# A change to a kernel

A Trainium2 kernel in raw Bass. Each change is traced through the code before it is run; then its result is given, and at the end why.

## The inputs

The reference program's inputs, by name, type and shape:

~~~text
x: float32 [16, 100, 512]
cond_1024: float32 [16, 512]
ctx_1024: float32 [16, 722, 512]
L0_xcond_W_mod: float32 [512, 3072]
L0_xcond_b_mod: float32 [3072]
L0_xcond_W_qkv: float32 [512, 1536]
L0_xcond_b_qkv: float32 [1536]
L0_xcond_W_proj: float32 [512, 512]
L0_xcond_b_proj: float32 [512]
L0_xcond_W_qc: float32 [512, 512]
L0_xcond_b_qc: float32 [512]
L0_xcond_W_kvc: float32 [512, 1024]
L0_xcond_b_kvc: float32 [1024]
L0_xcond_W_cproj: float32 [512, 512]
L0_xcond_b_cproj: float32 [512]
L0_xcond_W_mlp1: float32 [512, 2048]
L0_xcond_b_mlp1: float32 [2048]
L0_xcond_W_mlp2: float32 [2048, 512]
L0_xcond_b_mlp2: float32 [512]
~~~

## The kernel

This version passes the check below. Parts that the changes do not touch are left out, as marked.

~~~python
from contextlib import ExitStack
import concourse.bass as bass
from concourse import mybir
F32 = mybir.dt.float32
F32R = mybir.dt.float32r
I32 = mybir.dt.int32
ALU = mybir.AluOpType
ACT = mybir.ActivationFunctionType
AX = mybir.AxisListType
P = 128
B, N, D = 16, 100, 512
S = 722
NH, HD = 16, 32
MLP = 4 * D
FC = D // P
MC = MLP // P
GROUP_BATCHES = 4
GROUPS = B // GROUP_BATCHES
GT = GROUP_BATCHES * N
# ... lines 20 to 28 left out
for _name, _n in (("mod", 24), ("qk", 8), ("v", 4), ("proj", 4), ("qc", 4), ("kc", 4), ("vc", 4),
                  ("cproj", 4), ("mlp1", 16), ("mlp2", 4)):
    BIAS_OF[_name] = slice(_at, _at + _n)
# ... lines 32 to 42 left out
        before = base + SEED_STEPS + 3 * r
# ... lines 44 to 49 left out
def newton_rsqrt(pool, consts, sem, base, mean_var, var_eps, guess, work, neg_mean):
    def after(n):
        wait_apart(pool, consts, sem, base + n)
# ... lines 53 to 62 left out
def wait_apart(eng, consts, sem, value):
    if not isinstance(value, int):
        value = eng.snap(eng.to_reg(value))
    eng.wait_ge(consts, 48)
    eng.wait_ge(sem, value)
def product3(pe, out, lhs_hi, lhs_lo, rhs_hi, rhs_lo, chunks):
    for c in range(chunks):
        pe.matmul(out, lhs_hi(c), rhs_hi(c), start=(c == 0), stop=False)
        pe.matmul(out, lhs_hi(c), rhs_lo(c), start=False, stop=False)
        last = pe.matmul(out, lhs_lo(c), rhs_hi(c), start=False, stop=(c == chunks - 1))
    return last
class Shared:
    def __init__(self, nc, ctx):
        def sb(name, shape, dt=F32):
            return ctx.enter_context(nc.sbuf_tensor(name, shape, dt))
# ... lines 78 to 84 left out
        self.raw = sb("raw_weights", [P, 2, FC, 512])[:]
        self.consts = ctx.enter_context(nc.semaphore("consts"))
# ... lines 87 to 90 left out
def self_attention_stage(nc, sh, dram):
    GJ = GROUP_BATCHES
# ... lines 93 to 95 left out
    with ExitStack() as ctx:
        def sb(name, shape, dt=F32):
            return ctx.enter_context(nc.sbuf_tensor(name, shape, dt))
        def sem(name):
            return ctx.enter_context(nc.semaphore(name))
        bank = ctx.enter_context(nc.psum_tensor("bank1", [P, 8, 512], F32))
# ... lines 102 to 116 left out
        xm = sb("xm", [P, FC, GT])
# ... lines 118 to 128 left out
        a_hi = sb("a_hi", [P, FC, GT], F32R)
        a_lo = sb("a_lo", [P, FC, GT], F32R)
# ... lines 131 to 143 left out
        x_turned, xm_ready, x_split = sem("x_turned"), sem("xm_ready"), sem("x_split")
# ... lines 145 to 150 left out
        x1_turned, xn_back, xn_hi, xn_lo = (sem(n) for n in ("x1_turned", "xn_back", "xn_hi", "xn_lo"))
# ... lines 152 to 161 left out
        def groups(eng, front, body):
            front(0)
            with eng.Fori(0, GROUPS - 1) as g:
                body(g)
            body(GROUPS - 1, last=True)
        block = ctx.enter_context(nc.Block())
        @block.sync
        def _(sp):
            sp.dma_start(sh.bias, dram["bias_cols"]).then_inc(sh.consts, 16)
            sp.dma_start(sh.ident, dram["ident"]).then_inc(sh.consts, 16)
            sp.dma_start(sh.cond, dram["cond_t"]).then_inc(sh.consts, 16)
            def load_mod(m):
                if m >= 2:
                    sp.wait_ge(mod_mm, m - 1)
                sp.dma_start(sh.raw[:, m % 2], dram["w_mod"][:, :, m * 512:(m + 1) * 512]).then_inc(mod_landed[m % 2], 16)
            def load_weight(k):
                kind, q = chunks[k]
                raw, _, _ = weight(k)
                sp.dma_start(raw, dram["w_" + kind][:, :, q * 512:(q + 1) * 512]).then_inc(w_landed[k], 16)
# ... lines 181 to 187 left out
            for q in (1, 0):
                sp.wait_ge(mod_mm, 3 - q)
                sp.dma_start(sh.raw[:, q], dram["w_kvc"][:, :, q * 512:(q + 1) * 512]).then_inc(sh.kv_landed[q], 16)
            with sp.Fori(0, GROUPS) as g:
                wait_apart(sp, sh.consts, x1_stored, 16 * g)
                sp.wait_ge(x1_turned, GJ * g)
                sp.dma_start(xt[:], dram["x_t"][:, :, bass.ds(g * GT, GT)]).then_inc(xt_landed, 16)
                sp.wait_ge(x1_ready, FC * g + FC)
                sp.dma_start(dram["x1"][:, :, bass.ds(g * GT, GT)], xt[:]).then_inc(x1_stored, 16)
                sp.wait_ge(q_split, 2 * FC * g + 2 * FC)
                sp.dma_start(dram["q_hi"].rearrange("(f p) t -> p f t", p=P)[:, :, bass.ds(g * GT, GT)],
                             q_hi.bitcast(F32)).then_inc(q_stored, 16)
                sp.dma_start(dram["q_lo"].rearrange("(f p) t -> p f t", p=P)[:, :, bass.ds(g * GT, GT)],
                             q_lo.bitcast(F32)).then_inc(q_stored, 16)
            sp.wait_ge(x1_stored, 16 * GROUPS)
            sp.wait_ge(q_stored, 32 * GROUPS)
        @block.tensor
        def _(pe):
            def modulation(m):
# ... lines 207 to 209 left out
                for f in range(4):
                    for c in range(FC):
                        mm = pe.matmul(bank[:, m % 2, f * B:(f + 1) * B], sh.raw[:, m % 2, c, f * P:(f + 1) * P],
                                       sh.silu[:, c, :], start=(c == 0), stop=(c == FC - 1))
                mm.then_inc(mod_mm, 1)
            def turn_x(g, js, first=False):
                for j in js:
# ... lines 217 to 220 left out
                    if j >= 2:
                        pe.wait_ge(xm_ready, GJ * g + j - 1)
# ... lines 223 to 234 left out
            def body(g, last=False):
# ... lines 236 to 240 left out
                def product_qk(n):
# ... lines 242 to 245 left out
                    fs = slice(qk_tile(n) * P, (qk_tile(n) + 1) * P)
# ... lines 247 to 291 left out
                def project(c):
# ... lines 293 to 296 left out
                    for f in range(FC):
                        out, fs = bank[:, f, 0:GT], slice(f * P, (f + 1) * P)
                        pe.matmul(out, w_hi["proj"][:, c, fs], a_hi[:, c, :], start=(c == 0), stop=False)
                        pe.matmul(out, w_hi["proj"][:, c, fs], a_lo[:, c, :], start=False, stop=False)
                        mm = pe.matmul(out, w_lo["proj"][:, c, fs], a_hi[:, c, :], start=False, stop=(c == FC - 1))
# ... lines 302 to 304 left out
                pe.wait_ge(xm_ready, GJ * g + GJ)
# ... lines 306 to 330 left out
                if not last:
# ... lines 332 to 339 left out
                if not last:
                    turn_x(g + 1, (2, 3))
                for j in range(GJ):
# ... lines 343 to 350 left out
                    mm.then_inc(xn_back, 1)
                for f in range(FC):
                    if f == 0:
                        pe.wait_ge(xn_lo, GJ * g + GJ)
                    product3(pe, bank[:, f, 0:GT],
                             lambda c: w_hi["qc"][:, c, f * P:(f + 1) * P], lambda c: w_lo["qc"][:, c, f * P:(f + 1) * P],
                             lambda c: a_hi[:, c, :], lambda c: a_lo[:, c, :], FC).then_inc(q_mm, 1)
            groups(pe, front, body)
        @block.scalar
        def _(act):
            act.wait_ge(sh.consts, 48)
            act.activation(sh.silu, sh.cond, ACT.Silu).then_inc(silu_done, 1)
            def round_weights(ks):
                for k in ks:
                    raw, hi, _ = weight(k)
                    act.wait_ge(w_landed[k], 16)
                    act.activation(hi, raw, ACT.Copy).then_inc(w_hi_done, 1)
# ... lines 368 to 372 left out
            def modulate(g):
                for j in range(GJ):
# ... lines 375 to 378 left out
                    for f in range(FC):
                        last = act.activation(xm[:, f, j * N:(j + 1) * N], bank[:, 6 + j % 2, f * N:(f + 1) * N],
                                              ACT.Identity, bias=gp[:, f, j:j + 1], scale=gp[:, 4 + f, j:j + 1])
                    last.then_inc(xm_ready, 1)
            def body(g, last=False):
# ... lines 384 to 421 left out
                if not last:
                    modulate(g + 1)
                for j in range(GJ):
                    act.wait_ge(xn_back, GJ * g + j + 1)
                    act.activation(a_hi[:, :, j * N:(j + 1) * N],
# ... lines 427 to 434 left out
        def _(dve):
            dve.wait_ge(sh.consts, 48)
# ... lines 437 to 442 left out
            def split_weights(ks):
                for k in ks:
                    raw, hi, lo = weight(k)
                    dve.wait_ge(w_hi_done, k + 1)
                    dve.tensor_tensor(lo, raw, hi.bitcast(F32), ALU.subtract).then_inc(w_lo_done, 1)
# ... lines 448 to 450 left out
            def rstd_of_x(g):
                wait_apart(dve, sh.consts, st_a, GJ * g + GJ)
# ... lines 453 to 456 left out
            def normalise_x(g, js):
                dve.wait_ge(rstd_done_a, RSQRT_STEPS * g + RSQRT_STEPS)
                for j in js:
                    dve.tensor_scalar(x_tok[:, j, :], x_tok[:, j, :], mean_var_a[:, j, 0:1], rstd_a[:, j:j + 1],
                                      ALU.subtract, ALU.mult).then_inc(ln_a, 1)
            def split_x(g):
                for j in range(GJ):
                    sl = slice(j * N, (j + 1) * N)
                    dve.wait_ge(xm_ready, GJ * g + j + 1)
                    if j == 0:
                        dve.wait_ge(qk_mm, 2 * FC * g)
                    dve.tensor_copy(x_hi[:, :, sl], xm[:, :, sl]).then_inc(x_split, 1)
                    dve.wait_ge(x_split, 2 * GJ * g + 2 * j + 1)
                    dve.tensor_tensor(x_lo[:, :, sl], xm[:, :, sl], x_hi[:, :, sl].bitcast(F32),
                                      ALU.subtract).then_inc(x_split, 1)
# ... lines 472 to 488 left out
            def body(g, last=False):
# ... lines 490 to 492 left out
                def soften(u):
# ... lines 494 to 498 left out
                    dve.tensor_tensor(prob[u % 2][:].rearrange("p (b h) k -> p b h k", b=2), s,
                                      top[:, u % 2, :].rearrange("p (b h) -> p b h", b=2).unsqueeze(3).to_broadcast([N, 2, 4, N]),
                                      ALU.subtract).then_inc(sub_done, 1)
# ... lines 502 to 512 left out
                def split_att(f):
# ... lines 514 to 516 left out
                    dve.tensor_copy(a_hi[:, f, :], att_t[:]).then_inc(att_split, 1)
                    dve.wait_ge(att_split, 2 * FC * g + 2 * f + 1)
                    dve.tensor_tensor(a_lo[:, f, :], att_t[:], a_hi[:, f, :].bitcast(F32), ALU.subtract).then_inc(att_split, 1)
                for u in range(UNITS):
# ... lines 521 to 525 left out
                    if not last:
# ... lines 527 to 544 left out
                wait_apart(dve, sh.consts, st_b, GJ * g + GJ)
# ... lines 546 to 550 left out
                def lo_back(j):
                    sl = slice(j * N, (j + 1) * N)
                    dve.wait_ge(xn_hi, GJ * g + j + 1)
                    dve.tensor_tensor(a_lo[:, :, sl], bank[:, 4 + j % 2, 0:GT].rearrange("p (f t) -> p f t", f=FC),
                                      a_hi[:, :, sl].bitcast(F32), ALU.subtract).then_inc(xn_lo, 1)
                for j in range(GJ):
                    if j >= 2:
                        dve.wait_ge(xn_back, GJ * g + j - 1)
                    dve.tensor_scalar(xn[j % 2][:], bank[0:N, j, :], mean_var_b[:, j, 0:1], rstd_b[:, j:j + 1],
                                      ALU.subtract, ALU.mult).then_inc(ln_b, 1)
# ... lines 561 to 563 left out
                if not last:
                    split_x(g + 1)
                for f in range(FC):
# ... lines 567 to 569 left out
                    dve.tensor_tensor(q_lo[:, f, :], q32[f % 2][:], q_hi[:, f, :].bitcast(F32), ALU.subtract).then_inc(q_split, 1)
            groups(dve, front, body)
        @block.gpsimd
        def _(pool):
            pool.memset(v[:, :, :, HD:HD + 1], 1.0).then_inc(ones_set, 1)
            def load_x(g):
                pool.dma_start(x_tok[:], dram["x_tok"][:, bass.ds(g * GJ, GJ), :]).then_inc(x_landed, 16)
            def copy_modulation(g):
                pool.tensor_copy(gp[:], sh.mod[:, 0:8, bass.ds(g * GJ, GJ)]).then_inc(gp_ready, 1)
# ... lines 579 to 583 left out
            def body(g, last=False):
                wait_apart(pool, sh.consts, gated_done, FC * g)
                pool.tensor_copy(gate[:, 0:4, :], sh.mod[:, 8:12, bass.ds(g * GJ, GJ)]).then_inc(gate_ready, 1)
                pool.tensor_copy(gate[:, 4:8, :], sh.gate_bias[:, 0:4, bass.ds(g * GJ, GJ)]).then_inc(gate_ready, 1)
                if not last:
                    wait_apart(pool, sh.consts, x_turned, GJ * g + GJ)
                    load_x(g + 1)
                    wait_apart(pool, sh.consts, xm_ready, GJ * g + GJ)
                    copy_modulation(g + 1)
            groups(pool, front, body)
def cross_attention_stage(nc, sh, dram):
    TILES = [(t * P, min(P, S - t * P)) for t in range((S + P - 1) // P)]
    CT = len(TILES)
    HALF = S // 2
# ... lines 598 to 613 left out
    def done(seq, b, x):
        at = seq.index(x)
        if isinstance(b, int) and b < 0:
            return len([y for y in seq[:at + 1] if y not in OWN])
        if isinstance(b, int) and b == B - 1:
# ... lines 619 to 626 left out
    with ExitStack() as ctx:
        def sb(name, shape, dt=F32):
            return ctx.enter_context(nc.sbuf_tensor(name, shape, dt))
        def sem(name):
            return ctx.enter_context(nc.semaphore(name))
        bank = ctx.enter_context(nc.psum_tensor("bank2", [P, 8, 512], F32))
# ... lines 633 to 674 left out
        def steps(eng, step, modulation=None):
# ... lines 676 to 679 left out
            with eng.Fori(1, B - 2) as b:
                step(b)
            step(B - 2, last_ln=True)
            step(B - 1, last_ln=True, last=True)
        def own(b, last, x):
            if x in OWN:
                return not is_first(b)
            return not last
        def big_before(b, s, last):
            if s > 0:
                return [(b, x) for x in ENDS[s - 1] if x[0] != "T" and own(b, last, x)]
            return [] if is_first(b) else [(b - 1, x) for x in ENDS[NH - 1]]
        def turned_now(b, s, last):
            return [x for x in ENDS[s] if x[0] == "T" and own(b, last, x)]
        def is_first(b):
            return isinstance(b, int) and b < 0
        def is_int(b, n):
            return isinstance(b, int) and b == n
# ... lines 698 to 701 left out
        def _(sp):
            def load_ctx(m, t):
                at, n = TILES[t]
                sp.dma_start(c_raw[0:n, t, :], dram["ctx"][bass.ds(m, 1), at:at + n, :].rearrange("b s d -> (b s) d")
                             ).then_inc(ctx_landed[t], 16)
            def load_q(b, half):
                hs = slice(8 * half, 8 * half + 8)
                for i, name in enumerate(("q_hi", "q_hi", "q_lo")):
                    sp.dma_start(q_stack[i * HD:(i + 1) * HD, hs, :].bitcast(F32),
                                 dram[name].rearrange("(h d) t -> d h t", d=HD)[:, hs, bass.ds(b * N, N)]
                                 ).then_inc(q_landed[half], 16)
            def stack_k(f):
                for r in range(4):
                    rows = slice(r * HD, (r + 1) * HD)
# ... lines 716 to 718 left out
            def step(b, last_ln=False, last=False):
# ... lines 720 to 727 left out
                if not first:
                    wait_apart(sp, sh.consts, lo_done, splits_done(b, "K2b"))
# ... lines 730 to 734 left out
                    if not is_int(b, 0):
                        sp.wait_ge(att_ready, b)
                        sp.dma_start(dram["att"][:, bass.ds(b - 1, 1), :].rearrange("p b d -> p (b d)"), att[:]
                                     ).then_inc(att_stored, 16)
                if not last:
# ... lines 740 to 745 left out
            def load_modulation():
                sp.wait_ge(mod_mm, 1)
                sp.dma_start(sh.raw[:, 0], dram["w_mod"][:, :, 5 * 512:6 * 512]).then_inc(mod_landed[0], 16)
                sp.wait_ge(mod_mm, 2)
                sp.dma_start(sh.raw[:, 1], dram["w_cproj"]).then_inc(mod_landed[1], 16)
            for t in range(CT):
                load_ctx(0, t)
            for q in range(2):
                sp.wait_ge(w_lo_done, q + 1)
                sp.dma_start(sh.raw[:, q], dram["w_mod"][:, :, (3 + q) * 512:(4 + q) * 512]).then_inc(mod_landed[q], 16)
# ... lines 756 to 761 left out
        def _(pe):
            pe.wait_ge(w_lo_done, 2)
            pe.wait_ge(cleared, 3)
            def bank_freed(b, x):
                if x[0] == "T":
                    if x != "T0":
                        pe.wait_ge(lo_done, splits_done(b, f"T{int(x[1]) - 1}"))
                    elif not is_first(b) and not is_int(b, 0):
# ... lines 770 to 779 left out
            def piece(b, x):
# ... lines 781 to 787 left out
                elif x[0] == "V":
# ... lines 789 to 848 left out
            def step(b, last_ln=False, last=False):
                for s in range(NH):
                    if not is_first(b):
# ... lines 852 to 854 left out
                        elif not is_int(b, 0):
# ... lines 856 to 858 left out
                    for x in SLOTS[s]:
                        if own(b, last, x):
# ... lines 861 to 865 left out
                    elif s == 0 and not is_int(b, 0):
                        weigh(b - 1, 3)
            def modulation():
                for m in range(3):
# ... lines 870 to 872 left out
                    for f in range(4):
                        for c in range(FC):
                            mm = pe.matmul(bank[:, OUT + m % 2, f * B:(f + 1) * B], sh.raw[:, m % 2, c, f * P:(f + 1) * P],
# ... lines 876 to 883 left out
        def _(act):
            for q in range(2):
                act.wait_ge(sh.kv_landed[q], 16)
                act.activation(wkv_hi[:, :, q * 512:(q + 1) * 512], sh.raw[:, q], ACT.Copy).then_inc(w_hi_done, 1)
            def take(b, x):
# ... lines 889 to 894 left out
                elif x[0] == "V":
# ... lines 896 to 922 left out
            def step(b, last_ln=False, last=False):
                for s in range(NH):
                    for its_step, x in big_before(b, s, last):
                        take(its_step, x)
                    if not is_first(b):
                        if s >= 1:
                            copy_probs(b, s - 1)
                        elif not is_int(b, 0):
                            copy_probs(b - 1, NH - 1)
                    for x in turned_now(b, s, last):
# ... lines 933 to 939 left out
        def _(dve):
            for q in range(2):
                sl = slice(q * 512, (q + 1) * 512)
                dve.wait_ge(w_hi_done, q + 1)
                dve.tensor_tensor(wkv_lo[:, :, sl], sh.raw[:, q], wkv_hi[:, :, sl].bitcast(F32), ALU.subtract).then_inc(w_lo_done, 1)
# ... lines 945 to 949 left out
            def ln_seed(m):
                dve.wait_ge(st_done, CT * (m + 1))
                if not is_int(m, 0):
                    wait_apart(dve, sh.consts, ctx_normed, CT * m)
# ... lines 954 to 958 left out
            def take(b, x):
# ... lines 960 to 963 left out
                if x[0] == "T":
                    at, n = TILES[int(x[1])]
                    dve.tensor_tensor(c_lo[:, :, at:at + n], src.rearrange("p (c s) -> p c s", c=FC)[:, :, 0:n],
                                      c_hi[:, :, at:at + n].bitcast(F32), ALU.subtract).then_inc(lo_done, 1)
                else:
                    f, half = int(x[1]), "ab".index(x[2])
                    sl = slice(half * HALF, (half + 1) * HALF)
                    dve.scalar_tensor_tensor(out=k_lo[:, f % 2, sl], in0=src[:, half:half + HALF], scalar=sh.b("kc", f),
                                             in1=k_hi[:, f % 2, sl].bitcast(F32), op0=ALU.add, op1=ALU.subtract
# ... lines 973 to 982 left out
            def invert_totals(b, half):
                hs = slice(8 * half, 8 * half + 8)
# ... lines 985 to 997 left out
            def step(b, last_ln=False, last=False):
                for s in range(NH):
# ... lines 1000 to 1004 left out
                    for its_step, x in big_before(b, s, last):
                        take(its_step, x)
                    if not is_first(b):
                        if s >= 1:
                            copy_probs(b, s - 1)
                        elif again:
# ... lines 1011 to 1015 left out
                    for x in turned_now(b, s, last):
# ... lines 1017 to 1045 left out
        def _(pool):
# ... lines 1047 to 1049 left out
            def normalise_ctx(m):
                wait_apart(pool, sh.consts, seed_done, SEED_STEPS * (m + 1))
                newton_rsqrt(pool, sh.consts, newton_done, NEWTON_STEPS * m, mean_var[:], var_eps[:], rstd[:],
                             newton_work[:], neg_mean[:])
                pool.wait_ge(newton_done, NEWTON_STEPS * (m + 1))
                for t, (at, n) in enumerate(TILES):
                    if not is_int(m, 0):
                        wait_apart(pool, sh.consts, piece_mm, pieces_done(m - 2, f"T{t}"))
                    pool.tensor_scalar(c_norm[0:n, t, :], c_raw[0:n, t, :], neg_mean[0:n, t:t + 1], rstd[0:n, t:t + 1],
                                       ALU.add, ALU.mult).then_inc(ctx_normed, 1)
            def move_v(b, half):
                pool.wait_ge(v_copied, CT * (b + 1))
                if not is_int(b, 0):
                    wait_apart(pool, sh.consts, pv_mm, 4 * (b - 1) + 2 * half + 2)
                pool.tensor_copy(v_now[:, :, 256 * half:256 * half + 256], v_next[:, :, 256 * half:256 * half + 256]
                                 ).then_inc(v_moved[half], 1)
            def step(b, last_ln=False, last=False):
                if not is_first(b):
                    move_v(b, 1)
                if not last_ln:
                    normalise_ctx(b + 2)
                if not last:
                    move_v(b + 1, 0)
            normalise_ctx(0)
            steps(pool, step)
def mlp_stage(nc, sh, dram):
    GJ = GROUP_BATCHES
    PAIRS = GROUPS // 2
    HB = 2
    AHEAD = 4
    quarters = [("w_mlp1", q) for q in range(4)] + [("w_mlp2", q) for q in (3, 2, 1, 0)]
    with ExitStack() as ctx:
        def sb(name, shape, dt=F32):
            return ctx.enter_context(nc.sbuf_tensor(name, shape, dt))
        def sem(name):
            return ctx.enter_context(nc.semaphore(name))
        bank = ctx.enter_context(nc.psum_tensor("bank3", [P, 8, 512], F32))
        wc_hi, wc_lo = sb("wc_hi", [P, FC, D], F32R), sb("wc_lo", [P, FC, D], F32R)
        w1_hi = sb("w1_hi", [P, FC, MLP], F32R)
        with ExitStack() as place:
            w1_raw = place.enter_context(nc.sbuf_tensor("w1_raw", [P, FC, MLP], F32))
        w1_lo = sb("w1_lo", [P, FC, MLP], F32R)
        a_tok = [sb("a_tok", [N, GJ, D])[:]]
        a_hi, a_lo = [sb("a_hi3", [P, FC, GT], F32R)[:]], [sb("a_lo3", [P, FC, GT], F32R)[:]]
        xt, xm = [sb("xt3", [P, FC, GT])[:]], [sb("xm3", [P, FC, GT])[:]]
# ... lines 1095 to 1103 stand in the diff
        w2_hi = sb("w2_hi", [P, MC, D], F32R)
# ... lines 1105 to 1110 stand in the diff
        h_lo = [sb(f"h_lo{i}", [P, GT], F32R) for i in range(HB)]
        gp = sb("gp3", [P, 2, 8, GJ])
        gp2 = sb("gp3_gate", [P, 8, GJ])
        stats, mean_var = sb("stats3", [N, 2, GJ, 6]), sb("mean_var3", [N, 2, GJ, 2])
        var_eps, half_bits = sb("var_eps3", [N, 2, GJ]), sb("half_bits3", [N, 2, GJ], I32)
        rstd, newton_work = sb("rstd3", [N, 2, GJ]), sb("newton_work3", [N, GJ])
        w1_landed = [sem(f"w1_landed{i}") for i in range(2)]
        w2_landed = [sem(f"w2_landed{i}") for i in range(4)]
        w_hi_done, w_lo_done, c_hi_done, c_split, gp_ready = (
            sem(n) for n in ("w_hi_done3", "w_lo_done3", "c_hi_done3", "c_split", "gp_ready3"))
        a_landed, x1_landed = ([sem(f"{n}{i}") for i in range(2)] for n in ("a_landed", "x1_landed"))
        x2_stored, xm_stored = ([sem(f"{n}{i}") for i in range(2)] for n in ("x2_stored", "xm_stored"))
# ... lines 1123 to 1129 stand in the diff
        gp2_ready = sem("gp2_ready")
        def quarter(k):
            name, q = quarters[k]
            if name == "w_mlp1":
                return (w[:, :, q * 512:(q + 1) * 512] for w in (w1_raw, w1_hi, w1_lo))
            return (w[:, 4 * q:4 * q + 4, :] for w in (w2_raw, w2_hi, w2_lo))
        block = ctx.enter_context(nc.Block())
        @block.sync
        def _(sp):
            def load_quarter(k):
                name, q = quarters[k]
                raw, _, _ = quarter(k)
                if name == "w_mlp1":
                    if k >= 2:
                        sp.wait_ge(w_hi_done, k - 1)
                    sp.dma_start(raw, dram[name][:, :, q * 512:(q + 1) * 512]
                                 ).then_inc(w1_landed[k % 2], 16)
                else:
# ... lines 1148 to 1162 stand in the diff
                    sp.wait_ge(xn_back, GJ * (g - 1))
                sp.dma_start(a_tok[i], dram["att"][:, g * GJ:(g + 1) * GJ, :]).then_inc(a_landed[i], 16)
                if i == 1:
                    for s in (g - 1, g):
                        if g >= 2:
                            sp.wait_ge(x2_stored[s % 2], 16)
                        sp.dma_start(xt[s % 2], dram["x1"][:, :, s * GT:(s + 1) * GT]).then_inc(x1_landed[s % 2], 16)
                    if g == 1:
                        for k in range(4):
# ... lines 1172 to 1185 stand in the diff
                sp.dma_start(xt[0], dram["x2"][:, :, g * GT:(g + 1) * GT]).then_inc(x2_landed, 16)
                sp.wait_ge(y_ready, FC * g + FC)
                sp.dma_start(dram["out"][:, :, g * GT:(g + 1) * GT], xt[0]).then_inc(out_stored, 16)
            sp.wait_ge(out_stored, 16 * GROUPS)
        @block.tensor
        def _(pe):
            pe.wait_ge(c_split, 1)
            with pe.Fori(0, PAIRS) as p:
                for i in range(2):
                    g = 2 * p + i
                    for j in range(GJ):
                        if j == 0:
                            pe.wait_ge(a_landed[i], 16 * p + 16)
                            pe.wait_ge(normed, 2 * GJ * p)
                            pe.wait_ge(xm_ready, 2 * GJ * p)
                        if j >= 2:
                            pe.wait_ge(a_added, GJ * g + j - 1)
                        for f in range(FC):
                            mm = pe.transpose(bank[:, 4 * i + j % 2, f * N:(f + 1) * N], a_tok[i][:, j, f * P:(f + 1) * P],
                                              sh.ident[0:N, 0:N])
                        mm.then_inc(a_turned, 1)
                for i in range(2):
                    g = 2 * p + i
                    for f in range(FC):
                        if f == 0:
                            pe.wait_ge(a_split, 2 * GJ * g + 2 * GJ)
                            pe.wait_ge(a_added, GJ * g + GJ)
                        product3(pe, bank[:, 4 * i + f, 0:GT],
                                 lambda c: wc_hi[:, c, f * P:(f + 1) * P], lambda c: wc_lo[:, c, f * P:(f + 1) * P],
                                 lambda c: a_hi[i][:, c, :], lambda c: a_lo[i][:, c, :], FC).then_inc(c_mm, 1)
                for i in range(2):
                    g = 2 * p + i
                    for j in range(GJ):
                        if j == 0:
                            pe.wait_ge(x2_ready, FC * g + FC)
                        for f in range(FC):
                            mm = pe.transpose(bank[0:N, 4 * i + j, f * P:(f + 1) * P], xt[i][:, f, j * N:(j + 1) * N], sh.ident)
                        mm.then_inc(x2_turned, 1)
                for i in range(2):
                    g = 2 * p + i
                    for j in range(GJ):
                        pe.wait_ge(normed, GJ * g + max(j + 1, 4))
                        if j >= 2:
                            pe.wait_ge(xm_ready, GJ * g + j - 1)
                        for f in range(FC):
                            mm = pe.transpose(bank[:, 4 * i + 2 + j % 2, f * N:(f + 1) * N], a_tok[i][:, j, f * P:(f + 1) * P],
                                              sh.ident[0:N, 0:N])
                        mm.then_inc(xn_back, 1)
            pe.wait_ge(w_lo_done, 4)
            pe.wait_ge(normed, GJ * GROUPS)
            pe.wait_ge(xm_ready, GJ * GROUPS)
            with pe.Fori(0, PAIRS) as p:
                for i in range(2):
# ... lines 1239 to 1245 stand in the diff
                        product3(pe, bank[:, 4 + c % 4, 0:GT],
                                 lambda k: w1_hi[:, k, c * P:(c + 1) * P], lambda k: w1_lo[:, k, c * P:(c + 1) * P],
                                 lambda k: m_hi[i][:, k, :], lambda k: m_lo[i][:, k, :], FC).then_inc(h_mm, 1)
                    def output(c):
                        pe.wait_ge(h_split, 2 * MC * g + 2 * c + 2)
                        if c == 0:
                            pe.wait_ge(w_lo_done, len(quarters))
                            pe.wait_ge(gated_done, FC * g)
                        for f in range(FC):
                            out = bank[:, f, 0:GT]
                            fs = slice(f * P, (f + 1) * P)
                            pe.matmul(out, w2_hi[:, c, fs], h_hi[c % HB][:], start=(c == 0), stop=False)
                            pe.matmul(out, w2_lo[:, c, fs], h_hi[c % HB][:], start=False, stop=False)
                            mm = pe.matmul(out, w2_hi[:, c, fs], h_lo[c % HB][:], start=False, stop=(c == MC - 1))
                        mm.then_inc(y_mm, 1)
                    for c in range(AHEAD):
                        hidden(c)
                    for c in range(MC):
                        output(c)
                        if c + AHEAD < MC:
                            hidden(c + AHEAD)
        @block.scalar
        def _(act):
            act.activation(wc_hi[:], sh.raw[:, 1], ACT.Copy).then_inc(c_hi_done, 1)
            with act.Fori(0, PAIRS) as p:
                for i in range(2):
                    g = 2 * p + i
# ... lines 1273 to 1279 stand in the diff
                        last.then_inc(a_added, 1)
                for q in range(2):
                    qs = bass.ds((2 * p + q) * 512, 512)
                    act.wait_ge(w1_landed[q], 16 * p + 16)
                    act.activation(w1_hi[:, :, qs], w1_raw[:, :, qs], ACT.Copy).then_inc(w_hi_done, 1)
                for i in range(2):
                    g = 2 * p + i
                    for j in range(GJ):
                        act.wait_ge(xn_back, GJ * g + j + 1)
                        if j == 0:
                            act.wait_ge(gp_ready, 2 * p + 2)
                            act.wait_ge(a_split, 2 * GJ * (g + 1))
                        for f in range(FC):
                            last = act.activation(xm[i][:, f, j * N:(j + 1) * N], bank[:, 4 * i + 2 + j % 2, f * N:(f + 1) * N],
                                                  ACT.Identity, bias=gp[:, i, f, j:j + 1], scale=gp[:, i, 4 + f, j:j + 1])
                        last.then_inc(xm_ready, 1)
# ... lines 1296 to 1305 stand in the diff
                    for c in range(MC):
                        act.wait_ge(h_mm, MC * g + c + 1)
                        if c >= HB:
                            act.wait_ge(h_split, 2 * MC * g + 2 * (c - HB) + 2)
                        elif c == 0:
                            act.wait_ge(h_split, 2 * MC * g)
                        act.activation(hidden_raw[:, c % HB, :], bank[:, 4 + c % 4, 0:GT], ACT.Gelu_apprx_tanh,
                                       bias=sh.b("mlp1", c)).then_inc(gelu_done, 1)
                    act.wait_ge(y_mm, MC * g + MC)
                    act.wait_ge(gp2_ready, 2 * g + 2)
                    for f in range(FC):
                        act.wait_ge(y_ready, FC * g + (f - 1 if f >= 2 else 0))
                        for j in range(GJ):
                            last = act.activation(gated[:, f % 2, j * N:(j + 1) * N], bank[:, f, j * N:(j + 1) * N],
                                                  ACT.Identity, bias=gp2[:, 4 + f, j:j + 1], scale=gp2[:, f, j:j + 1])
                        last.then_inc(gated_done, 1)
        @block.vector
        def _(dve):
            dve.wait_ge(c_hi_done, 1)
            dve.tensor_tensor(wc_lo[:], sh.raw[:, 1], wc_hi[:].bitcast(F32), ALU.subtract).then_inc(c_split, 1)
            with dve.Fori(0, PAIRS) as p:
                for i in range(2):
                    g = 2 * p + i
                    for j in range(GJ):
# ... lines 1330 to 1336 stand in the diff
                                          ALU.subtract).then_inc(a_split, 1)
                for i in range(2):
                    g = 2 * p + i
                    for f in range(FC):
                        dve.wait_ge(c_mm, FC * g + f + 1)
                        if f == 0:
                            dve.wait_ge(x1_landed[i], 16 * p + 16)
                        dve.scalar_tensor_tensor(out=xt[i][:, f, :], in0=bank[:, 4 * i + f, 0:GT], scalar=sh.b("cproj", f),
                                                 in1=xt[i][:, f, :], op0=ALU.add, op1=ALU.add).then_inc(x2_ready, 1)
                for i in range(2):
                    g = 2 * p + i
                    for j in range(GJ):
                        dve.wait_ge(x2_turned, GJ * g + j + 1)
                        dve.bn_stats(stats[:, i, j, :], bank[0:N, 4 * i + j, :]).then_inc(st_done, 1)
                    wait_apart(dve, sh.consts, st_done, GJ * g + GJ)
                    for j in range(GJ):
                        dve.bn_aggr(mean_var[:, i, j, :], stats[:, i, j, :]).then_inc(mv_done, 1)
# ... lines 1354 to 1361 stand in the diff
                        dve.tensor_scalar(a_tok[i][:, j, :], bank[0:N, 4 * i + j, :], mean_var[:, i, j, 0:1], rstd[:, i, j:j + 1],
                                          ALU.subtract, ALU.mult).then_inc(normed, 1)
                for q in range(2):
                    qs = bass.ds((2 * p + q) * 512, 512)
# ... lines 1366 to 1386 stand in the diff
                        dve.wait_ge(gelu_done, MC * g + c + 1)
                        if c >= HB:
                            dve.wait_ge(y_mm, MC * g + c - HB + 1)
                        elif c == 0:
                            dve.wait_ge(y_mm, MC * g)
                        dve.tensor_copy(h_hi[c % HB][:], hidden_raw[:, c % HB, :]).then_inc(h_split, 1)
# ... lines 1393 to 1403 stand in the diff
                wait_apart(pool, sh.consts, xm_ready, 2 * GJ * p)
                for i in range(2):
                    pool.tensor_copy(gp[:, i], sh.mod[:, 12:20, bass.ds((2 * p + i) * GJ, GJ)]).then_inc(gp_ready, 1)
                for i in range(2):
                    g = 2 * p + i
                    wait_apart(pool, sh.consts, x2_ready, FC * g + FC)
# ... lines 1410 to 1418 stand in the diff
                pool.tensor_copy(gp2[:, 4:8, :], sh.gate_bias[:, 4:8, bass.ds(g * GJ, GJ)]).then_inc(gp2_ready, 1)
def build(nc, x_tok, x_t, ctx_tok, cond_t, bias_cols, ident, w_mod, w_qkv, w_proj, w_qc, w_kvc, w_cproj, w_mlp1, w_mlp2, out):
    dram = {"x_tok": x_tok, "x_t": x_t, "ctx": ctx_tok, "cond_t": cond_t, "bias_cols": bias_cols, "ident": ident,
            "w_mod": w_mod, "w_qkv": w_qkv, "w_proj": w_proj, "w_qc": w_qc, "w_kvc": w_kvc, "w_cproj": w_cproj,
            "w_mlp1": w_mlp1, "w_mlp2": w_mlp2, "out": out}
    dram["x1"] = nc.dram_tensor("scratch_x1", (P, FC, B * N), F32, kind="Internal").ap()
# ... lines 1425 to 1431 stand in the diff
        self_attention_stage(nc, sh, dram)
        cross_attention_stage(nc, sh, dram)
        mlp_stage(nc, sh, dram)
_INS = ["x_tok", "x_t", "ctx_tok", "cond_t", "bias_cols", "ident", "w_mod", "w_qkv", "w_proj", "w_qc", "w_kvc",
        "w_cproj", "w_mlp1", "w_mlp2"]
def kernel(x, cond_1024, ctx_1024, L0_xcond_W_mod, L0_xcond_b_mod, L0_xcond_W_qkv, L0_xcond_b_qkv,
           L0_xcond_W_proj, L0_xcond_b_proj, L0_xcond_W_qc, L0_xcond_b_qc, L0_xcond_W_kvc, L0_xcond_b_kvc,
           L0_xcond_W_cproj, L0_xcond_b_cproj, L0_xcond_W_mlp1, L0_xcond_b_mlp1, L0_xcond_W_mlp2,
           L0_xcond_b_mlp2):
    import numpy as _np
    import concourse.bacc as _bacc
    from concourse import mybir as _mybir
    from concourse.bass_utils import run_bass_kernel_spmd as _run
    def chunked(w):
        return _np.ascontiguousarray(_np.asarray(w).reshape(-1, 128, w.shape[1]).transpose(1, 0, 2))
    x = _np.asarray(x)
    biases = [L0_xcond_b_mod, L0_xcond_b_qkv, L0_xcond_b_proj, L0_xcond_b_qc, L0_xcond_b_kvc,
              L0_xcond_b_cproj, L0_xcond_b_mlp1, L0_xcond_b_mlp2]
    laid = {
        "x_tok": _np.ascontiguousarray(x.transpose(1, 0, 2)),
        "x_t": chunked(x.reshape(-1, x.shape[2]).T),
        "ctx_tok": _np.ascontiguousarray(ctx_1024),
        "cond_t": chunked(_np.asarray(cond_1024).T),
        "bias_cols": _np.ascontiguousarray(_np.concatenate([_np.asarray(b) for b in biases]).reshape(-1, 128).T),
        "ident": _np.eye(128, dtype=_np.float32),
        "w_mod": chunked(L0_xcond_W_mod), "w_qkv": chunked(L0_xcond_W_qkv), "w_proj": chunked(L0_xcond_W_proj),
        "w_qc": chunked(L0_xcond_W_qc), "w_kvc": chunked(L0_xcond_W_kvc), "w_cproj": chunked(L0_xcond_W_cproj),
        "w_mlp1": chunked(L0_xcond_W_mlp1), "w_mlp2": chunked(L0_xcond_W_mlp2),
    }
    nc = _bacc.Bacc("TRN2", target_bir_lowering=False, num_devices=1)
    arrays, args = {}, []
    for name in _INS:
        a = laid[name]
        arrays[f"in_{name}_dram"] = a
        args.append(nc.dram_tensor(f"in_{name}_dram", a.shape, _mybir.dt.from_np(a.dtype), kind="ExternalInput").ap())
    args.append(nc.dram_tensor("out_0_dram", (P, FC, B * N), _mybir.dt.float32, kind="ExternalOutput").ap())
    build(nc, *args)
    r = _run(nc, [arrays], core_ids=[0])
    got = _np.asarray(r.results[0]["out_0_dram"])
    return _np.ascontiguousarray(got.transpose(2, 1, 0).reshape(B, N, D))
~~~

## The check

Each version is built for the chip and then run in the instruction-level simulator with its race detector on. The run must end, and the outputs must be finite and agree with the reference within bounds. A version can fail by a data race, a semaphore race, a deadlock, NaN or inf, wrong values, a read of memory that it has not written, or a refusal by the build. The simulator fills memory that was never written with NaN and refuses most reads of bytes that still belong to an earlier tile. The race detector takes semaphore waits and drains, with what follows from them, as order. Queue order serves between TensorE's matmuls and transposes, except in the row-tile case below; on another engine it does not order a compute instruction's write after an earlier compute instruction's read, whatever the distance. It also counts as data races, when nothing orders them, two engines on one PSUM bank and 32-partition quadrant, reads included; two matmuls from different row tiles of one tiling mode into one bank and quadrant; and two Pool instructions in which different Q7 cores both read or both write the same 16 partitions, the cores being counted from each operand's start partition. A wait on an engine's compute instruction covers its earlier compute instructions. Most reads of SBUF or PSUM bytes last written under another tensor's name are refused, padding included.

## Change 1, to the kernel above

~~~diff
--- before.py
+++ after.py
@@ -1095,9 +1095,9 @@
         with ExitStack() as place:
             def early(name, shape, dt=F32):
                 return place.enter_context(nc.sbuf_tensor(name, shape, dt))[:]
+            xm.append(early("xm3_1", [P, FC, GT]))
             a_tok.append(early("a_tok_1", [N, GJ, D]))
             xt.append(early("xt3_1", [P, FC, GT]))
-            xm.append(early("xm3_1", [P, FC, GT]))
             early("gap", [P, MC * D - GJ * D - 2 * FC * GT])
             a_hi.append(early("a_hi3_1", [P, FC, GT], F32R))
             a_lo.append(early("a_lo3_1", [P, FC, GT], F32R))
@@ -1105,6 +1105,7 @@
         with ExitStack() as place:
             w2_raw = place.enter_context(nc.sbuf_tensor("w2_raw", [P, MC, D], F32))
         w2_lo = sb("w2_lo", [P, MC, D], F32R)
+        m_raw = [sh.raw[:, i, :, 0:GT] for i in range(2)]
         m_hi, m_lo = [wc_hi[:, :, 0:GT], a_hi[0]], [wc_lo[:, :, 0:GT], a_lo[0]]
         hidden_raw, gated = xm[0][:, 0:HB, :], xm[0][:, HB:FC, :]
         h_hi = [sb(f"h_hi{i}", [P, GT], F32R) for i in range(HB)]
@@ -1123,7 +1124,7 @@
         a_added = sem("a_added")
         a_turned, a_split, c_mm, x2_ready, x2_turned = (sem(n) for n in ("a_turned", "a_split", "c_mm", "x2_ready", "x2_turned"))
         st_done, mv_done, rstd_done, normed = (sem(n) for n in ("st_done3", "mv_done3", "rstd_done3", "normed3"))
-        xn_back, xm_ready, xm_split = sem("xn_back3"), sem("xm_ready3"), sem("xm_split3")
+        xn_back, xm_ready, m_split = sem("xn_back3"), sem("xm_ready3"), sem("m_split")
         m_landed, x2_landed, out_stored = [sem(f"m_landed{i}") for i in range(2)], sem("x2_landed"), sem("out_stored")
         h_mm, gelu_done, h_split, y_mm, gated_done, y_ready = (
             sem(n) for n in ("h_mm", "gelu_done", "h_split", "y_mm", "gated_done3", "y_ready"))
@@ -1148,15 +1149,15 @@
                     sp.dma_start(raw, dram[name][:, 4 * q:4 * q + 4, :]).then_inc(w2_landed[k - 4], 16)
             def load_mlp_input(g):
                 if g >= 2:
-                    sp.wait_ge(h_mm, MC * (g - 1))
-                elif g == 1:
-                    sp.wait_ge(xm_stored[0], 32 * PAIRS)
-                    sp.wait_ge(xm_stored[1], 32 * PAIRS)
+                    sp.wait_ge(m_split, 2 * FC * (g - 1))
                 else:
+                    sp.wait_ge(xm_stored[g], 16)
+                    sp.wait_ge(c_split, 1)
+                if g == 3:
+                    sp.wait_ge(xm_stored[1], 32)
+                elif g == 2:
                     sp.wait_ge(xm_stored[0], 32)
-                    sp.wait_ge(c_mm, FC * GROUPS)
-                sp.dma_start(m_hi[g % 2].bitcast(F32), dram["xm_hi"][:, :, g * GT:(g + 1) * GT]).then_inc(m_landed[g % 2], 16)
-                sp.dma_start(m_lo[g % 2].bitcast(F32), dram["xm_lo"][:, :, g * GT:(g + 1) * GT]).then_inc(m_landed[g % 2], 16)
+                sp.dma_start(m_raw[g % 2], dram["xm"][:, :, g * GT:(g + 1) * GT]).then_inc(m_landed[g % 2], 16)
             for g in range(GROUPS):
                 i = g % 2
                 if g >= 2:
@@ -1172,14 +1173,15 @@
                             load_quarter(k)
             load_quarter(4)
             load_quarter(5)
+            sp.wait_ge(c_mm, FC * GROUPS)
             load_mlp_input(0)
-            sp.wait_ge(xm_stored[1], 32 * PAIRS)
+            load_mlp_input(1)
             load_quarter(6)
             load_quarter(7)
             for i in range(2):
                 sp.wait_ge(x2_stored[i], 16 * PAIRS)
             for g in range(GROUPS):
-                if g + 1 < GROUPS:
+                if 2 <= g + 1 < GROUPS:
                     load_mlp_input(g + 1)
                 if g >= 1:
                     sp.wait_ge(out_stored, 16 * g)
@@ -1239,7 +1241,7 @@
                     g = 2 * p + i
                     def hidden(c):
                         if c == 0:
-                            pe.wait_ge(m_landed[i], 32 * p + 32)
+                            pe.wait_ge(m_split, 2 * FC * (g + 1))
                             pe.wait_ge(gelu_done, MC * g)
                         if c >= 4:
                             pe.wait_ge(gelu_done, MC * g + c - 3)
@@ -1273,7 +1275,7 @@
                     for j in range(GJ):
                         act.wait_ge(a_turned, GJ * g + j + 1)
                         if j == 0:
-                            act.wait_ge(xm_split, 4 * GJ * p)
+                            act.wait_ge(xm_stored[i], 16 * p)
                         for f in range(FC):
                             last = act.activation(xm[i][:, f, j * N:(j + 1) * N], bank[:, 4 * i + j % 2, f * N:(f + 1) * N],
                                                   ACT.Identity, bias=sh.b("vc", f))
@@ -1296,10 +1298,12 @@
             for k in range(4, 8):
                 act.wait_ge(w2_landed[k - 4], 16)
                 if k == 5:
-                    act.wait_ge(xm_split, 2 * GJ * GROUPS)
                     act.wait_ge(x2_stored[1], 16 * PAIRS)
+                if k == 7:
+                    act.wait_ge(xm_stored[1], 16 * PAIRS)
                 raw, hi, _ = quarter(k)
                 act.activation(hi, raw, ACT.Copy).then_inc(w_hi_done, 1)
+            act.wait_ge(xm_stored[0], 16 * PAIRS)
             with act.Fori(0, PAIRS) as p:
                 for i in range(2):
                     g = 2 * p + i
@@ -1330,7 +1334,7 @@
                         sl = slice(j * N, (j + 1) * N)
                         dve.wait_ge(a_added, GJ * g + j + 1)
                         if j == 0:
-                            dve.wait_ge(xm_stored[i], 32 * p)
+                            dve.wait_ge(c_mm, 2 * FC * p)
                         dve.tensor_copy(a_hi[i][:, :, sl], xm[i][:, :, sl]).then_inc(a_split, 1)
                         dve.wait_ge(a_split, 2 * GJ * g + 2 * j + 1)
                         dve.tensor_tensor(a_lo[i][:, :, sl], xm[i][:, :, sl], a_hi[i][:, :, sl].bitcast(F32),
@@ -1354,8 +1358,6 @@
                     dve.wait_ge(mv_done, GJ * g + GJ)
                     rsqrt(dve, rstd_done, RSQRT_STEPS * g, mean_var[:, i], var_eps[:, i], half_bits[:, i], rstd[:, i],
                           newton_work[:])
-                for i in range(2):
-                    g = 2 * p + i
                     dve.wait_ge(rstd_done, RSQRT_STEPS * g + RSQRT_STEPS)
                     for j in range(GJ):
                         dve.wait_ge(a_turned, GJ * g + GJ)
@@ -1366,21 +1368,22 @@
                     dve.wait_ge(w_hi_done, 2 * p + q + 1)
                     dve.tensor_tensor(w1_lo[:, :, qs], w1_raw[:, :, qs], w1_hi[:, :, qs].bitcast(F32),
                                       ALU.subtract).then_inc(w_lo_done, 1)
-                for i in range(2):
-                    g = 2 * p + i
-                    for j in range(GJ):
-                        sl = slice(j * N, (j + 1) * N)
-                        dve.wait_ge(xm_ready, GJ * g + j + 1)
-                        dve.wait_ge(c_mm, FC * g + FC)
-                        dve.tensor_copy(a_hi[i][:, :, sl], xm[i][:, :, sl]).then_inc(xm_split, 1)
-                        dve.wait_ge(xm_split, 2 * GJ * g + 2 * j + 1)
-                        dve.tensor_tensor(a_lo[i][:, :, sl], xm[i][:, :, sl], a_hi[i][:, :, sl].bitcast(F32),
-                                          ALU.subtract).then_inc(xm_split, 1)
+            def split_input(g, i):
+                for f in range(FC):
+                    if f == 0:
+                        dve.wait_ge(m_landed[i], 16 * (g // 2) + 16 if isinstance(g, int) else 8 * (g - i) + 16)
+                        dve.wait_ge(h_mm, MC * (g - 1) if not isinstance(g, int) or g >= 2 else 0)
+                    dve.tensor_copy(m_hi[i][:, f, :], m_raw[i][:, f, :]).then_inc(m_split, 1)
+                    dve.wait_ge(m_split, 2 * FC * g + 2 * f + 1)
+                    dve.tensor_tensor(m_lo[i][:, f, :], m_raw[i][:, f, :], m_hi[i][:, f, :].bitcast(F32),
+                                      ALU.subtract).then_inc(m_split, 1)
+            dve.wait_ge(c_mm, FC * GROUPS)
+            split_input(0, 0)
             for k in range(4, 8):
                 raw, hi, lo = quarter(k)
                 dve.wait_ge(w_hi_done, k + 1)
                 dve.tensor_tensor(lo, raw, hi.bitcast(F32), ALU.subtract).then_inc(w_lo_done, 1)
-            with dve.Fori(0, PAIRS) as p:
+            def mlp_pair(p, last=False):
                 for i in range(2):
                     g = 2 * p + i
                     for c in range(MC):
@@ -1393,11 +1396,16 @@
                         dve.wait_ge(h_split, 2 * MC * g + 2 * c + 1)
                         dve.tensor_tensor(h_lo[c % HB][:], hidden_raw[:, c % HB, :], h_hi[c % HB][:].bitcast(F32),
                                           ALU.subtract).then_inc(h_split, 1)
+                        if c == MC // 2 and not (last and i == 1):
+                            split_input(g + 1, (i + 1) % 2)
                     for f in range(FC):
                         if f == 0:
                             dve.wait_ge(x2_landed, 16 * g + 16)
                         dve.wait_ge(gated_done, FC * g + f + 1)
                         dve.tensor_tensor(xt[0][:, f, :], xt[0][:, f, :], gated[:, f % 2, :], ALU.add).then_inc(y_ready, 1)
+            with dve.Fori(0, PAIRS - 1) as p:
+                mlp_pair(p)
+            mlp_pair(PAIRS - 1, last=True)
         @block.gpsimd
         def _(pool):
             with pool.Fori(0, PAIRS) as p:
@@ -1410,9 +1418,8 @@
                     pool.dma_start(dram["x2"][:, :, bass.ds(g * GT, GT)], xt[i]).then_inc(x2_stored[i], 16)
                 for i in range(2):
                     g = 2 * p + i
-                    wait_apart(pool, sh.consts, xm_split, 2 * GJ * g + 2 * GJ)
-                    pool.dma_start(dram["xm_hi"][:, :, bass.ds(g * GT, GT)], a_hi[i].bitcast(F32)).then_inc(xm_stored[i], 16)
-                    pool.dma_start(dram["xm_lo"][:, :, bass.ds(g * GT, GT)], a_lo[i].bitcast(F32)).then_inc(xm_stored[i], 16)
+                    wait_apart(pool, sh.consts, xm_ready, GJ * g + GJ)
+                    pool.dma_start(dram["xm"][:, :, bass.ds(g * GT, GT)], xm[i]).then_inc(xm_stored[i], 16)
             with pool.Fori(0, GROUPS) as g:
                 wait_apart(pool, sh.consts, gated_done, FC * g)
                 pool.tensor_copy(gp2[:, 0:4, :], sh.mod[:, 20:24, bass.ds(g * GJ, GJ)]).then_inc(gp2_ready, 1)
@@ -1425,7 +1432,7 @@
     dram["q_hi"] = nc.dram_tensor("scratch_q_hi", (D, B * N), F32, kind="Internal").ap()
     dram["q_lo"] = nc.dram_tensor("scratch_q_lo", (D, B * N), F32, kind="Internal").ap()
     dram["att"] = nc.dram_tensor("scratch_att", (N, B, D), F32, kind="Internal").ap()
-    for name in ("x2", "xm_hi", "xm_lo"):
+    for name in ("x2", "xm"):
         dram[name] = nc.dram_tensor("scratch_" + name, (P, FC, B * N), F32, kind="Internal").ap()
     with ExitStack() as ctx:
         sh = Shared(nc, ctx)
~~~

### Trace

1. The diff, in order.
 - `xm3_1` is placed before `a_tok_1` and `xt3_1`.
 - `m_raw` is new: views of `sh.raw`.
 - `xm_split` becomes `m_split`.
 - SP `load_mlp_input` makes one fp32 load from `dram["xm"]` into `m_raw`, with new waits. Inputs 0 and 1 load up front, after a `c_mm` wait.
 - PE `hidden(0)` waits on `m_split`.
 - ACT: the first write of `xm[i]` waits on `xm_stored[i]`; weight steps k=5 and k=7 change; one wait comes before the Gelu loop.
 - DVE: the `a_hi` guard becomes `c_mm`; the rsqrt and normalise loops merge; the xm split is removed; `split_input` is added; the last pair is peeled.
 - Pool stores `xm[i]` once. DRAM scratch is `x2` and `xm`.

2. Placement, in floats per partition. `xm3_1` is 0..1599, `a_tok_1` 1600..3647, `xt3_1` 3648..5247, and the gap runs to 8191. `a_hi3_1` and `a_lo3_1` follow at 8192..11391. `w2_hi` takes 0..8191, and `w2_raw`, then `w2_lo`, start at 8192. The total does not change. Is each overlay freed?
 - k=4 writes quarter 3 of `w2_hi`, 6144..8191: only gap.
 - k=5 writes 4096..6143, over `xt3_1`. ACT waits `x2_stored[1]` for 32, and its `xn_back` waits cover the PE transposes of `xt[1]`.
 - k=6 writes 2048..4095, over `a_tok_1` and the rest of `xt3_1`. The last `a_tok_1` reader is the `xn_back` transpose, whose count ACT has waited for.
 - k=7 writes 0..2047, over `xm3_1` and `a_tok_1`. `act.wait_ge(xm_stored[1], 16 * PAIRS)` is 32, both stores.
 `w2_raw` quarters 1 and 0 land on `a_hi3_1`/`a_lo3_1` (offsets 0..3199). SP has waited `c_mm` for 16, which is after PE's last read, and PE's own `a_split` wait puts DVE's accesses before it. Quarters 3 and 2 start at offset 4096, clear of both.

3. `xm[i]` reuse. Pair 0: ACT writes `a_added` data, DVE splits it, and ACT rewrites it after `a_split` reaches 2*GJ*(g+1). Pool stores after `xm_ready` reaches GJ*g+GJ. Pair 1: ACT waits `xm_stored[i]` for 16 before rewriting. DVE's reads were already covered by the `a_split` wait, so losing `xm_split` leaves no reader open. After the loops `xm[0]` becomes `hidden_raw`/`gated`; ACT waits `xm_stored[0]` for 32 first.

4. Can two stores share `xm_stored[0]` in flight, so that SP's wait for 16 is met by a mixture? The Trainium skill's DMA page warns of exactly that. The store for g=2 needs `xm_ready` 12, which ACT reaches only after `xm_stored[0]` is 16. The same holds for i=1 with g=3. The stores are serial, so 16 means store g=0 or g=1 landed, and 32 means both. SP uses 16 for g=0,1 and 32 for g=2,3: correct.

5. `a_hi[i]` reuse in the first loop. At p=1 DVE waits `c_mm` 8, all of pair 0. PE waited `a_split` 16 before its g=1 products, so DVE's own earlier reads of `a_hi` are ordered too. No store reads `a_hi` any longer.

6. Merged rsqrt/normalise. Does `newton_work` get overwritten early? Group i=0 now waits for all its `rstd_done` steps before i=1 starts, so order is stronger. PE may reach `normed` 4 earlier and transpose into banks 2 and 3; DVE is then on banks 4..7, and its reads of banks 0..3 are what `normed` counts. At p=1, `x2_turned` follows PE's wait for `normed` 8, which covers the reads of `mean_var` and `rstd` before their rewrite.

7. `m_raw` first writes. `sh.raw[:, 1]` holds w_cproj, read by ACT and then by DVE for `c_split`. SP waits `c_split` 1 and also `c_mm` 16. Shape [P, FC, 400] matches the DRAM slice, and the tensor name stays raw_weights. Rewrite for g=2 waits `m_split` 8, the end of split 0; for g=3, 16, the end of split 1. `m_landed[i]` therefore never has two loads in flight.

8. `split_input` counts.
 - (0,0): `m_landed[0]` 16. It writes `wc_hi`/`wc_lo` after `c_mm` 16, which follows `c_split` through PE's first wait.
 - (1,1), in the loop at g=0, c=8: 16, and `h_mm` 0. It writes `a_hi[0]`/`a_lo[0]`, last read before `c_mm` 16.
 - (2,0): 32, `h_mm` 16: group 0's hidden products are done.
 - (3,1), integers: 16*(3//2)+16 = 32, `h_mm` 32: group 1's are done.
 DVE's earlier reads of `m_hi` are ordered, since PE waited `m_split` 8 or 16 before those products. Inner waits are 2*FC*g+2f+1, giving 1, 9, 17 and 25 at f=0, matching two increments per chunk. PE waits 8, 16, 24, 32.

9. Does anything wait in a circle? Group 0's DVE at c=8 needs load 1, issued before the output loop. Group 1's c=8 needs load 2, issued by SP after group 0's `y_ready` and `m_split` 8, both past. Group 2's c=8 needs load 3, after group 1's `y_ready` and `m_split` 16, both past. `h_mm` 32 is complete before group 2 starts. DVE's `split_input(0, 0)` needs SP's `c_mm` 16 and `xm_stored[0]` 16, neither depending on the w2 splits behind it. ACT at k=6 waits for SP, which needs only `c_mm` and the first xm stores. The literal wait for 0 already occurs in `split_x(0)`.

10. Operands and values. `tensor_copy` fp32 to F32R and the subtraction are the forms used by `split_x`. Every group stores unsplit `xm` and splits the same numbers later, so the hi/lo sum is as before. The peeled loop covers p=0 and p=1, and `last and i == 1` drops a split of group 4. `xm_split` and `xm_hi` have no printed use left.

11. The riskiest new access is `split_input(3, 1)` overwriting `a_hi[0]` beside live matmuls; `h_mm` 32 closes it. Next is `w2_hi` quarter 0 over `xm3_1`, closed at k=7. No fault was found, so the forecast is a clean run.

Verdict before the run: it passes the check (chance of passing: 90 in 100).

### Result

The version failed with a data race.

~~~text
RaceCondition: Single-core race (core 0)
WRITE(xt3) without proper synchronization with prior op READ(xt3) which is PE instruction #9121, but this WRITE is only synchronized with PE instructions through #9120. The current op is SDMA packets on HWDGE queue of SP (qSPDynamicHW) engines 0,1,2,3,4,5,6,7,8,9,10,11,12,13,14,15 (#1027 on engine 0).
Prior Instruction I-7127 :  PE Matmult wait:S[x2_ready]>=R[PE_tmp_7019] out=[dt.float32@bank3_set:[[4096, 100], [1, 128]]] in=[dt.float32@identity_set:[[128, 128], [1, 128]], dt.float32@xt3_set:[[1600, 128], [1, 100]]] start_tensor_calc=True stop_tensor_calc=True is_transpose=True tile_size=(128, 128) tile_position=(0, 0) 
Current Instruction I-6920 :  SP DMACopy wait:S[x2_stored1]>=32 out=[dt.float32@xt3_set:[[1600, 128], [400, 4], [1, 400]]] in=[dt.float32@scratch_x2_set:[[1600, 512], [1, 1], [1, 400]]] queue=qSPDynamicHW mode=Copy oob_is_err=True cce_op=AluOpType.bypass single_packet=False ant_dge_precooked=False  update:S[x2_landed]+=16
~~~

## Trying a fix

SP's load of `dram["x2"]` into `xt[0]` is unordered after PE #9121, a transpose that reads `xt3`; SP knows PE only through #9120. SP's `c_mm` wait for 16 reaches the last pair's products, just before those transposes. The current wait, `x2_stored1` for 32, adds nothing about PE: Pool stores x2 after `x2_ready`, beside the transposes. The old code waited for 64 on both `xm_stored`, which came after the last split, `xm_ready`, `xn_back` and so every transpose of `xt[0]`. The change cut this to 16 for inputs 0 and 1. A repair must order SP after group 2's transposes, `x2_turned` 12. Waiting for all 16 before the output loads does so without delaying `load_mlp_input`. `xt[1]` is already covered by ACT's `xn_back` waits.

~~~diff
--- before.py
+++ after.py
@@ -1181,4 +1181,5 @@
             for i in range(2):
                 sp.wait_ge(x2_stored[i], 16 * PAIRS)
+            sp.wait_ge(x2_turned, GJ * GROUPS)
             for g in range(GROUPS):
                 if 2 <= g + 1 < GROUPS:
~~~

`x2_turned` rises once for each of four slices in four groups, so 16 is reachable and covers every PE read of `xt[0]`. DVE's update and Pool's store are already ordered by `x2_stored`. No circle arises: SP has issued all weight and first-loop loads before this wait. The remaining risk is another order that the old `xm_stored` waits gave; the overlays, `m_raw` and `m_hi` recounted clean, so a pass is likely. Chance of passing: 88 in 100.

The patched version passed the check.

The run confirms that the `x2_turned` wait closes the reported race with no deadlock; the patched version was not run on a chip. It cures the fault, though 12 would do: counts 13 to 16 belong to `xt[1]`, so overlap with those four transpose groups is given up. The cause says the change "cut this to 16 for inputs 0 and 1"; the 64 stood at input 1, while input 0 waited for 32 on `xm_stored[0]`, one group's two stores.

## Why change 1 failed

Before the change a second line also protected the reload: `sp.wait_ge(xm_stored[1], 32 * PAIRS)`, which stood on its own ahead of `load_quarter(6)` and was deleted.

The deciding rule is the check's and that of the Trainium skill's architecture page: engines run independently, and unsynchronised access to the same memory is a real hazard. A chip could transpose group 0's rows in place of group 2's. The store's latency makes that unlikely, but nothing excludes it (not run).

The trace in hindsight. No step visited `sp.dma_start(xt[0], dram["x2"]...)`. Step 1 did not list the deleted `sp.wait_ge(xm_stored[1], 32 * PAIRS)`, nor the same values lost from the `g == 1` branch of `load_mlp_input`, as removed waits. Steps 4, 7 and 9 then checked the new SP waits for the xm stores, for `m_raw` and for a cycle, as if the deleted waits had guarded nothing but the xm loads.

Step 2 asked the right question for `xt[1]`: it named the PE transposes and closed them with ACT's `xn_back` waits. Asking it again for `xt[0]`, with its accesses by DVE, by Pool's store and by PE's transposes set against SP's waits, would have left PE open.

Step 11's "No fault was found" rested on that gap. The counts in steps 5 and 8 hold on a recount, and the patched version keeps them.

To carry over. When a change deletes or lowers a wait, follow what that wait implied transitively, and recheck every later buffer reuse on that queue, and on the engines that wait for it, against all of the buffer's earlier readers and writers. A completed store of a buffer does not by itself order another engine's read of it; of such reads, only those ordered before the store follow from it.
